# A change to a kernel

A Trainium2 kernel in Tile for eight cores. Each change is traced through the code before it is run; then its result is given, and at the end why.

## The inputs

From the reference program:

~~~python
kernel_name = 'mk_adaln_ffn_d1_seqx_r8_b13512'
~~~

The reference program's inputs, by name, type and shape, before any split over the cores:

~~~text
x: bfloat16 [32, 32, 256]
cond_2048: bfloat16 [32, 256]
L0_cond_coupling: bfloat16 [256, 256]
L0_cond_bias: bfloat16 [256]
L0_ffn_router_w: bfloat16 [256, 32]
L0_ffn_w_gate: bfloat16 [32, 256, 96]
L0_ffn_w_up: bfloat16 [32, 256, 96]
L0_ffn_w_down: bfloat16 [32, 96, 256]
L0_ffn_ws_gate: bfloat16 [256, 512]
L0_ffn_ws_up: bfloat16 [256, 512]
L0_ffn_ws_down: bfloat16 [512, 256]
~~~

## The kernel

This version passes the check below.

~~~python
import concourse.bass as bass
import concourse.tile as tile
from concourse import mybir
from concourse.dve_ops import TENSOR_ADD_SAT
F32 = mybir.dt.float32
BF16 = mybir.dt.bfloat16
ALU = mybir.AluOpType
ACT = mybir.ActivationFunctionType
T, NB, H, NJ = 32, 4, 256, 2
DT, EPS, ALPHA, BETA, CLAMP = 0.01, 0.08, 0.7, 0.8, 20.0
SHARD = ("core_a", "core_b", "hbm")
NE, NI, NS = 32, 96, 512
NK = NE * NI // 128
BOUNDS = (0, 8, 16, 24, 32)
def input_shard_spec():
    return {"x": (SHARD, None, None), "cond_2048": (SHARD, None)}
def linear_coefs():
    c = DT * EPS / 2.0
    b = BETA
    keys = ("pi", "Q", "R2", "R3", "R4")
    def comb(*terms):
        return {k: sum(f * v.get(k, 0.0) for f, v in terms) for k in keys}
    pi, Q, R2, R3, R4 = ({k: 1.0} for k in keys)
    p2 = comb((1 - c * b, pi), (c / 200, Q))
    p3 = comb((1, pi), (c / 200, R2), (-c * b, p2))
    p4 = comb((1, pi), (2 * c / 200, R3), (-2 * c * b, p3))
    w = comb((1 / 3, p2), (2 / 3, p3), ((1 - c * b) / 3, p4), (-1 / 3, pi), (c / 200, R4))
    sd2 = comb((-1, pi))
    sd3 = comb((1, Q), (-1, p2))
    sd4 = comb((1 / 3, Q), (-2 / 3, p3))
    sda = comb((1 / 3, R2), (2 / 3, R3), (-2 / 3, p3), (-1 / 3, p4))
    ps = w["R4"]
    w = {k: (v if k == "pi" else v / ps) for k, v in w.items()}
    for r in (sd2, sd3, sd4, sda):
        r["pi"] *= ps
    return dict(sd2=sd2, sd3=sd3, sd4=sd4, sda=sda, w=w), ps
class Feeder:
    def __init__(self):
        self.q = {"pe": [], "act": [], "dve": [], "pool": [], "sp": []}
        self.now = 0
    def add(self, eng, cost, fn, deps=()):
        item = dict(eng=eng, cost=cost, fn=fn, deps=list(deps), at=None)
        self.q[eng].append(item)
        return item
    LAG = {"pe": dict(act=8, dve=7, pe=0, pool=8), "act": dict(act=1, dve=4, pe=4, pool=4), "dve": dict(act=2, dve=1, pe=2, pool=2),
           "pool": dict(act=4, dve=4, pe=4, pool=1)}
    def ready(self, item, strict):
        for d in item["deps"]:
            if d["at"] is None or (strict and self.now - d["at"] < self.LAG[d["eng"]][item["eng"]]):
                return False
        return True
    def feed(self, eng, budget, tick=1):
        q = self.q[eng]
        i = 0
        while i < len(q):
            if q[i]["cost"] <= budget and self.ready(q[i], True):
                item = q.pop(i)
                item["fn"]()
                item["at"] = self.now
                budget -= item["cost"]
            elif eng == "pe":
                break
            else:
                i += 1
        self.now += tick
    def drain_one(self, eng):
        q = self.q[eng]
        if q and self.ready(q[0], False):
            item = q.pop(0)
            item["fn"]()
            item["at"] = self.now
            return True
        return False
    def drain(self):
        while any(self.q.values()):
            moved = False
            for eng in ("pe", "act", "dve", "pool", "sp"):
                moved = self.drain_one(eng) or moved
            assert moved, {k: len(v) for k, v in self.q.items()}
def kernel(tc, ins, outs):
    nc = tc.nc
    out = outs[0]
    x, cond = ins["x"], ins["cond_2048"]
    coup, bias = ins["L0_cond_coupling"], ins["L0_cond_bias"]
    eng = mybir.EngineType
    LC, PS = linear_coefs()
    PLO, PHI = (-CLAMP - ALPHA / BETA) / PS, (CLAMP - ALPHA / BETA) / PS
    with (
        tc.sbuf_pool(name="const", bufs=1) as cp,
        tc.sbuf_pool(name="work", bufs=3) as wp,
        tc.sbuf_pool(name="ffn", bufs=2) as fp,
        tc.tile_pool(name="dram", bufs=2, space=bass.MemoryType.DRAM) as dp,
    ):
        xt = cp.tile([128, H], BF16, name="xt")
        cb = cp.tile([NB, H], BF16, name="cb")
        bb = cp.tile([1, H], BF16, name="bb")
        cr = cp.tile([128, NJ, H], BF16, name="cr")
        nc.sync.dma_start(out=cb[:], in_=cond[:, :])
        nc.scalar.dma_start(out=cr[:], in_=coup[:, :].rearrange("(j m) k -> m j k", m=128))
        nc.sync.dma_start(out=xt[:], in_=x[:, :, :].rearrange("b t h -> t b h"))
        nc.sync.dma_start(out=bb[:], in_=bias[None, :])
        xtl = cp.tile([32, H], BF16, name="xtl")
        rwb = cp.tile([128, NJ, NE], BF16, name="rwb")
        wg = cp.tile([128, NJ, NE * NI], BF16, name="wg")
        wu = cp.tile([128, NJ, NE * NI], BF16, name="wu")
        wd = cp.tile([128, NK, H], BF16, name="wd")
        sg_w = cp.tile([128, NJ, NS], BF16, name="sg_w")
        su_w = cp.tile([128, NJ, NS], BF16, name="su_w")
        sd_w = cp.tile([128, 4, H], BF16, name="sd_w")
        nc.sync.dma_start(out=rwb[:], in_=ins["L0_ffn_router_w"][:, :].rearrange("(j p) e -> p j e", p=128))
        nc.sync.dma_start(out=sg_w[:], in_=ins["L0_ffn_ws_gate"][:, :].rearrange("(j p) s -> p j s", p=128))
        nc.sync.dma_start(out=su_w[:], in_=ins["L0_ffn_ws_up"][:, :].rearrange("(j p) s -> p j s", p=128))
        for e0 in (0, 16):
            for w, src in ((wg, "L0_ffn_w_gate"), (wu, "L0_ffn_w_up")):
                for j in range(NJ):
                    nc.sync.dma_start(out=w[:, j, e0 * NI:(e0 + 16) * NI].rearrange("p (e i) -> p e i", i=NI),
                                      in_=ins[src][e0:e0 + 16, j * 128:(j + 1) * 128, :].rearrange("e p i -> p e i"))
        for k0 in (0, NK // 2):
            nc.sync.dma_start(out=wd[:, k0:k0 + NK // 2, :],
                              in_=ins["L0_ffn_w_down"][:, :, :].rearrange("e i h -> (e i) h").rearrange("(k p) h -> p k h", p=128)[:, k0:k0 + NK // 2, :])
        nc.sync.dma_start(out=sd_w[:], in_=ins["L0_ffn_ws_down"][:, :].rearrange("(k p) h -> p k h", p=128))
        for th in range(2):
            nc.sync.dma_start(out=xtl[th * 16:th * 16 + 16, :], in_=x[:, BOUNDS[-2] + th * 4:BOUNDS[-2] + th * 4 + 4, :])
        CT = cp.tile([128, NJ, H], BF16, name="CT")
        CT23 = cp.tile([128, NJ, H], BF16, name="CT23")
        CT13 = cp.tile([128, NJ, H], BF16, name="CT13")
        ehat = cp.tile([128, T, 3, NJ, NB], F32, name="ehat")
        qtr = cp.tile([128, NJ, BOUNDS[-2] + 1, NB], F32, name="qtr")
        qft = cp.tile([128, NJ, 32], F32, name="qft")
        yT = cp.tile([128, NJ, T * NB], BF16, name="yT")
        ones = cp.tile([1, 128], BF16, name="ones")
        pb = cp.tile([128, 8], F32, name="pb")
        pi0 = cp.tile([128, 8], F32, name="pi0")
        q0 = cp.tile([128, 8], F32, name="q0")
        warm = cp.tile([128, 1], F32, name="warm")
        ident = cp.tile([128, 128], BF16, name="ident")
        emask = cp.tile([128, 8], BF16, name="emask")
        base = cp.tile([128, 3 * 128], BF16, name="base")
        rep4 = cp.tile([128, 32, 4], BF16, name="rep4")
        sel = cp.tile([128, 3, 128], BF16, name="sel")
        cws = [(cp.tile([32, NE], BF16, name=f"cwz{i}"), cp.tile([128, 8, 32], BF16, name=f"cwm{i}")) for i in range(2)]
        q2s = [cp.tile([128, 2, NJ, 128], BF16, name=f"q2{i}") for i in range(3)]
        zer = cp.tile([128, 32], BF16, name="zer")
        Qxs = [cp.tile([128, 8, 4], F32, name=f"Qx{i}") for i in range(2)]
        KF = [cp.tile([128, 8, 4], F32, name=f"KF{i}") for i in range(5)]
        KT = {}
        with tc.psum_pool(name="scan", bufs=1) as sp, tc.manual_schedule(engines={eng.PE, eng.Activation, eng.DVE, eng.Pool}):
            nc.gpsimd.memset(ident[:], 0.0)
            nc.gpsimd.affine_select(out=ident[:], in_=ident[:], compare_op=ALU.not_equal, fill=1.0,
                                    base=0, pattern=[[-1, 128]], channel_multiplier=1)
            nc.vector.memset(warm[:], 0.0)
            nc.scalar.activation(warm[:], warm[:], ACT.Silu)
            nc.vector.memset(zer[:], 0.0)
            nc.vector.memset(ones[:], 1.0)
            for kf, (U, r) in zip(KF, ((200.0, 1.0), (200.0, 1.0), (200.0, 1.0), (200.0 / 3.0, 1.0 / 3.0), (200.0, 2.0 / 3.0))):
                nc.vector.memset(kf[:], 0.0)
                nc.vector.memset(kf[:, :, 0], -r / (3.0 * U ** 3))
                nc.vector.memset(kf[:, :, 2], r / U)
            for qx in Qxs:
                nc.vector.memset(qx[:], 0.0)
            for key, cols in (("pi", ("sd3", "sd4", "sda", "w")), ("Q", ("sd4", "sda", "w"))):
                kt = KT[key] = cp.tile([128, len(cols), 8], F32, name=f"K{key}")
                for i, col in enumerate(cols):
                    nc.vector.memset(kt[:, i, :], LC[col][key])
            for z, m in cws:
                nc.vector.memset(z[:], 0.0)
                nc.vector.memset(m[:], 0.0)
            for q2 in q2s:
                nc.vector.memset(q2[:], 0.0)
            R = [[sp.tile([128, 512], F32, name=f"R{i}{b}") for b in range(2)] for i in range(2)]
            for i in range(2):
                for b in range(2):
                    nc.tensor.matmul(R[i][b][:, 0:32], lhsT=ident[:], rhs=zer[:], start=True, stop=True)
            pc = sp.tile([128, 16], BF16, name="lgT")
            for j in range(NJ):
                nc.tensor.transpose(pc[:, j * 4:j * 4 + 4], cb[:, j * 128:(j + 1) * 128], ident[0:4, 0:4])
            nc.vector.tensor_scalar_mul(q0[:], pc[:, 0:8], 200.0)
            T0 = wp.tile([128, 8], BF16, name="Tt")
            nc.scalar.activation(T0[:], q0[:], ACT.Tanh, scale=1.0 / 200.0)
            nc.vector.tensor_scalar(pi0[:], pc[:, 0:8], 1.0 / PS, -ALPHA / BETA / PS, op0=ALU.mult, op1=ALU.add)
            for o in (Qxs[0][:, :, 1:4], R[1][0][:, 0:8], R[1][1][:, 0:32].rearrange("p (e c) -> p e c", c=4)[:, :, 1:4]):
                src = q0[:].unsqueeze(2).broadcast_to((128, 8, 3)) if len(o.shape) == 3 else q0[:]
                nc.vector.tensor_scalar(o, src, 200.0 * CLAMP, -200.0 * CLAMP, op0=ALU.min, op1=ALU.max)
            nc.vector.tensor_scalar(pb[:], pi0[:], LC["sd2"]["pi"], -ALPHA / BETA, op0=ALU.mult, op1=ALU.add)
            for jk in range(NJ):
                pT = sp.tile([128, H], BF16, name=f"GU{jk}")
                for jm in range(NJ):
                    nc.tensor.transpose(pT[:, jm * 128:(jm + 1) * 128], cr[:, jm, jk * 128:(jk + 1) * 128], ident[:])
                if jk == 0:
                    nc.vector.tensor_copy(CT[:, jk, :], pT[:])
                else:
                    nc.scalar.copy(CT[:, jk, :], pT[:])
            px = sp.tile([128, NJ, 128], F32, name="O")
            for j in range(NJ):
                nc.tensor.matmul(px[:, j, :], lhsT=xt[:, j * 128:(j + 1) * 128], rhs=ident[:], start=(j == 0), stop=False, skip_group_check=True)
            def add_bias(ta, tb):
                for j in range(NJ):
                    nc.tensor.matmul(px[:, j, ta:tb], lhsT=bb[:, j * 128:(j + 1) * 128], rhs=ones[:, ta:tb], start=False, stop=True, skip_group_check=True)
            add_bias(0, 2 * NB)
            nc.vector.tensor_tensor(KF[0][:, :, 3].rearrange("p (j b) -> p j b", b=NB), px[:, :, 0:NB], pb[:].rearrange("p (j b) -> p j b", b=NB), op=ALU.add)
            def ehat_first(t, c):
                f = 2.0 / 3.0 if c == 1 else 1.0
                nc.vector.tensor_scalar(ehat[:, t, c], px[:, :, t * NB:(t + 1) * NB], f, -f * ALPHA / BETA, op0=ALU.mult, op1=ALU.add)
            for jk in range(NJ):
                nc.scalar.mul(CT23[:, jk, :], CT[:, jk, :], 2.0 / 3.0)
            fd = Feeder()
            def ehat_item(ta, tb, j):
                def f():
                    nc.vector.tensor_scalar_add(ehat[:, ta:tb, 0, j, :], px[:, j, ta * NB:tb * NB].rearrange("p (t b) -> p t b", b=NB), -ALPHA / BETA)
                return f
            i_x = fd.add("pe", 8, lambda: add_bias(2 * NB, 128))
            i_e = [fd.add("dve", 130, ehat_item(ta, tb, j), [i_x]) for ta, tb in ((2, 10), (10, 18), (18, 25), (25, T)) for j in range(NJ)]
            def ehat_part(ta, tb, c):
                def f():
                    nc.scalar.activation(ehat[:, ta:tb, c], ehat[:, ta:tb, 0], ACT.Copy, scale=2.0 / 3.0 if c == 1 else 1.0)
                return f
            def sel_items():
                st = {}
                def rep():
                    nc.gpsimd.tensor_copy(rep4[:], ident[:, 0:4].unsqueeze(1).broadcast_to((128, 32, 4)))
                    nc.gpsimd.memset(emask[:], 1.0)
                def one():
                    nc.gpsimd.memset(base[:], 1.0)
                def cut_e(mul, b0):
                    return lambda: nc.gpsimd.affine_select(out=emask[:], in_=emask[:], compare_op=ALU.is_ge, fill=0.0, base=3 * b0,
                                                           pattern=[[-4 * mul, 8]], channel_multiplier=mul)
                def cut_b(mul, b0):
                    return lambda: nc.gpsimd.affine_select(out=base[:], in_=base[:], compare_op=ALU.is_ge, fill=0.0, base=(NI - 1) * b0,
                                                           pattern=[[mul, 384]], channel_multiplier=-NI * mul)
                def mm(m):
                    def f():
                        if m == 0:
                            st["p"] = sp.tile([128, 384], F32, name="lgT")
                        nc.tensor.matmul(st["p"][:, m * 128:(m + 1) * 128], lhsT=rep4[:].rearrange("p g a -> p (g a)"),
                                         rhs=base[:, m * 128:(m + 1) * 128], start=True, stop=True)
                    return f
                def ev(m):
                    def f():
                        nc.scalar.copy(sel[:, m, :], st["p"][:, m * 128:(m + 1) * 128])
                    return f
                last = [fd.add("pool", 1, f) for f in (rep, one, cut_b(1, 0), cut_b(-1, 1), cut_e(1, 0), cut_e(-1, 1))]
                p = [fd.add("pe", 5, mm(m), last) for m in range(3)]
                for m in range(3):
                    fd.add("act", 200, ev(m), [p[-1]])
            sel_items()
            for ta, tb in ((2, 7), (7, 12), (12, 17), (17, 22), (22, 27), (27, T)):
                for c in (1, 2):
                    fd.add("act", 240, ehat_part(ta, tb, c), i_e if tb > 25 else i_e[0:2] if tb <= 10 else i_e[0:6])
            def route(NT, rows, lgp, cwz, cwm, tl, late=False):
                st = {}
                def mk(name, shape, dt=F32):
                    st[name] = tl(shape, dt, name)
                    return st[name]
                def r_max():
                    nc.vector.max(mk("m8", [32, 8])[rows, :], lgp()[rows, 0:NE])
                def r_nm():
                    nc.vector.tensor_scalar_mul(mk("nm", [32, 1])[rows, :], st["m8"][rows, 0:1], -0.5)
                def r_mk():
                    nc.vector.tensor_scalar(mk("mk", [32, NE])[rows, :], lgp()[rows, 0:NE], st["m8"][rows, 3:4], None, op0=ALU.is_ge)
                def r_th():
                    nc.scalar.activation(mk("th", [32, NE])[rows, :], lgp()[rows, 0:NE], ACT.Tanh, bias=st["nm"][rows, :], scale=0.5)
                def r_dn():
                    nc.vector.tensor_scalar(mk("dn", [32, NE])[rows, :], st["th"][rows, :], -1.0, 1.0, op0=ALU.mult, op1=ALU.add)
                def r_e1():
                    nc.vector.scalar_tensor_tensor(mk("e1", [32, NE])[rows, :], in0=st["th"][rows, :], scalar=1.0, op0=ALU.add, in1=st["mk"][rows, :], op1=ALU.mult)
                def r_dna():
                    nc.scalar.activation(mk("dn", [32, NE])[rows, :], st["th"][rows, :], ACT.Copy, scale=-1.0, bias=1.0)
                def r_nma():
                    nc.scalar.activation(mk("nm", [32, 1])[rows, :], st["m8"][rows, 0:1], ACT.Copy, scale=-0.5)
                def r_rc():
                    nc.vector.reciprocal(mk("rc", [32, NE])[rows, :], st["dn"][rows, :])
                def r_ex():
                    nc.vector.scalar_tensor_tensor(mk("ex", [32, NE])[rows, :], in0=st["th"][rows, :], scalar=1.0, op0=ALU.add, in1=st["rc"][rows, :], op1=ALU.mult)
                def r_ems():
                    nc.vector.scalar_tensor_tensor(mk("em", [32, NE])[rows, :], in0=lgp()[rows, 0:NE], scalar=st["m8"][rows, 3:4], op0=ALU.is_ge,
                                                   in1=st["ex"][rows, :], op1=ALU.mult, accum_out=mk("ss", [32, 1])[rows, :])
                def r_em():
                    nc.vector.tensor_tensor(cwz[rows, :], st["e1"][rows, :], st["rc"][rows, :], op=ALU.mult)
                def r_ss():
                    nc.vector.reduce_sum(mk("ss", [32, 1])[rows, :], cwz[rows, :], axis=mybir.AxisListType.X)
                def r_rs():
                    nc.vector.reciprocal(mk("rs", [32, 1])[rows, :], st["ss"][rows, :])
                def r_cw():
                    nc.scalar.activation(cwz[rows, :], st["em"][rows, :], ACT.Copy, scale=st["rs"][rows, :])
                def r_tr():
                    nc.vector.transpose(mk("cwT", [32, 32], BF16)[:], cwz[:])
                def r_cm():
                    nc.vector.tensor_tensor(cwm[0:32, :, 0:NT], st["cwT"][:, 0:NT].unsqueeze(1).broadcast_to((32, 8, NT)),
                                            emask[0:32, :].unsqueeze(2).broadcast_to((32, 8, NT)), op=ALU.mult)
                if late:
                    return [("dve", r_max), ("dve", r_nm), ("dve", r_mk), ("act", r_th), ("dve", r_dn), ("dve", r_e1), ("dve", r_rc), ("dve", r_em),
                            ("dve", r_tr), ("dve", r_cm), ("dve", r_ss), ("dve", r_rs)], st
                return [("dve", r_max), ("act", r_nma), ("act", r_th), ("act", r_dna), ("dve", r_rc), ("dve", r_ex), ("dve", r_ems),
                        ("dve", r_rs), ("act", r_cw), ("dve", r_tr), ("dve", r_cm)], st
            def mm_logits(dst, q2, part):
                for j in range(NJ):
                    nc.tensor.matmul(dst, lhsT=q2[:, part, j, :], rhs=rwb[:, j, :], start=(part == 0 and j == 0), stop=(part == 1 and j == NJ - 1))
            def mm_bcast(dst, cwm, m, NT):
                nc.tensor.matmul(dst, lhsT=sel[:, m, :], rhs=cwm[:, :, 0:NT], start=True, stop=True)
            def mm_gu(G, U, kind, i, cols, qbc):
                for dst, we, ws in ((G, wg, sg_w), (U, wu, su_w)):
                    for j in range(NJ):
                        w = (we if kind == "e" else ws)[:, j, i * 128:(i + 1) * 128]
                        nc.tensor.matmul(dst[:, cols], lhsT=w, rhs=qbc[j], start=(j == 0), stop=(j == NJ - 1))
            TILES = [("s", k) for k in range(4)] + [("e", 3 * g + m) for m in range(3) for g in range(8)]
            def chunk(c):
                t0, t1 = BOUNDS[c], BOUNDS[c + 1]
                NT = (t1 - t0) * NB
                tok = slice(t0 * NB, t1 * NB)
                rows = slice(0, NT)
                q2 = q2s[c % 2]
                qbc = [q2[:, 0, j, 0:NT] for j in range(NJ)]
                qsrc = qtr[:, :, t0 + 1:t1 + 1, :].rearrange("p j t b -> p j (t b)")
                cwz, cwm = cws[c % 2]
                st = {}
                def conv_hi():
                    nc.scalar.activation(q2[:, 0, :, 0:NT], qsrc, ACT.Copy, scale=1.0 / 200.0)
                def conv_lo():
                    nc.vector.scalar_tensor_tensor(q2[:, 1, :, 0:NT], in0=qsrc, scalar=1.0 / 200.0, op0=ALU.mult, in1=q2[:, 0, :, 0:NT], op1=ALU.subtract)
                i_conv = [fd.add("act", 200, conv_hi)]
                i_lo = fd.add("dve", 130, conv_lo, i_conv)
                def logits():
                    st["lg"] = sp.tile([128, 512], F32, name="lgT")
                    for part in range(2):
                        mm_logits(st["lg"][:, 0:NE], q2, part)
                def bcast(ms):
                    def f():
                        if 0 in ms:
                            st["cbc"] = fp.tile([128, NK * NT], BF16, name="cbc")
                        st["cbp"] = sp.tile([128, 512], F32, name="lgT")
                        for i, m in enumerate(ms):
                            mm_bcast(st["cbp"][:, i * 8 * NT:(i + 1) * 8 * NT], cwm, m, NT)
                    return f
                def bevac(ms):
                    def f():
                        nc.scalar.copy(st["cbc"][:, ms[0] * 8 * NT:(ms[-1] + 1) * 8 * NT], st["cbp"][:, 0:len(ms) * 8 * NT])
                    return f
                NG = 4
                n = len(TILES) // NG
                groups = [TILES[i * n:(i + 1) * n] for i in range(NG)]
                gs = [{} for _ in range(NG)]
                i_cb = []
                downs = []
                def gu(gi, slot):
                    def f():
                        if slot == 0:
                            gs[gi]["GU"] = sp.tile([128, 512], F32, name=f"GU{gi % 2}")
                        mm_gu(gs[gi]["GU"], gs[gi]["GU"][:, 256:512], *groups[gi][slot], slice(slot * NT, (slot + 1) * NT), qbc)
                    return f
                def silu(gi):
                    def f():
                        gs[gi]["sg"] = fp.tile([128, 256], BF16, name="sg", bufs=8)
                        nc.scalar.activation(gs[gi]["sg"][:, 0:n * NT], gs[gi]["GU"][:, 0:n * NT], ACT.Silu)
                    return f
                def cpu(gi):
                    def f():
                        gs[gi]["ub"] = fp.tile([128, 256], BF16, name="ub", bufs=8)
                        nc.scalar.copy(gs[gi]["ub"][:, 0:n * NT], gs[gi]["GU"][:, 256:256 + n * NT])
                    return f
                def mulc(gi, s0, s1):
                    def f():
                        g = gs[gi]
                        if "sc" not in g:
                            g["sc"] = fp.tile([128, 256], BF16, name="sc", bufs=8)
                        k0 = gi * n + s0 - 4
                        nc.vector.tensor_tensor(g["sc"][:, s0 * NT:s1 * NT], g["sg"][:, s0 * NT:s1 * NT],
                                                st["cbc"][:, k0 * NT:(k0 + s1 - s0) * NT], op=ALU.mult)
                    return f
                def mulh(gi, s0, s1):
                    def f():
                        g = gs[gi]
                        if "h" not in g:
                            g["h"] = fp.tile([128, 256], BF16, name="h", bufs=8)
                        src = g["sc"] if groups[gi][s0][0] == "e" else g["sg"]
                        nc.vector.tensor_tensor(g["h"][:, s0 * NT:s1 * NT], src[:, s0 * NT:s1 * NT], g["ub"][:, s0 * NT:s1 * NT], op=ALU.mult)
                    return f
                def down(gi, s0, s1):
                    def f():
                        for slot in range(s0, s1):
                            if gi == 0 and slot == 0:
                                st["O"] = sp.tile([128, NJ, NT], F32, name="O")
                            kind, i = groups[gi][slot]
                            w = wd if kind == "e" else sd_w
                            for j in range(NJ):
                                nc.tensor.matmul(st["O"][:, j, :], lhsT=w[:, i, j * 128:(j + 1) * 128],
                                                 rhs=gs[gi]["h"][:, slot * NT:(slot + 1) * NT],
                                                 start=(gi == 0 and slot == 0 and j == 0), stop=(gi == NG - 1 and slot == n - 1),
                                                 skip_group_check=True)
                    return f
                ig0 = [fd.add("pe", 4, gu(0, s_), i_conv) for s_ in range(3)]
                p = fd.add("pe", 4, logits, [i_lo])
                ig0 += [fd.add("pe", 4, gu(0, s_), i_conv) for s_ in range(3, n)]
                for e_, r in route(NT, rows, lambda: st["lg"], cwz, cwm, lambda sh, dt, nm: fp.tile(sh, dt, name=nm))[0]:
                    p = fd.add(e_, 100 if e_ == "dve" else 150, r, [p])
                i_cw = p
                su = []
                for gi in range(NG):
                    ig = ig0 if gi == 0 else [fd.add("pe", 4, gu(gi, s_), i_conv + (su[gi - 2] if gi >= 2 else [])) for s_ in range(n)]
                    if gi >= 2:
                        ms = ((0, 1), (2,))[gi - 2]
                        prev = fd.add("pe", 6 * len(ms), bcast(ms), [i_cw] + i_cb)
                    su.append([fd.add("act", 50 + 27 * NT * n // 32, silu(gi), ig), fd.add("act", 50 + 27 * NT * n // 32, cpu(gi), ig)])
                    if gi >= 2:
                        i_cb.append(fd.add("act", 50 + 27 * NT * 8 * len(ms) // 32, bevac(ms), [prev]))
                for gi in range(NG):
                    i_s, i_u = su[gi]
                    s0 = 0
                    while s0 < n:
                        kind = groups[gi][s0][0]
                        s1 = s0 + 1
                        while s1 < n and s1 - s0 < 4 and groups[gi][s1][0] == kind:
                            s1 += 1
                        dm = [i_s, i_u]
                        if kind == "e":
                            dm = [fd.add("dve", 130, mulc(gi, s0, s1), [i_s] + (i_cb[0:1] if gi * n + s1 - 4 <= 16 else i_cb)), i_u]
                        ih = fd.add("dve", 130, mulh(gi, s0, s1), dm)
                        for a in range(s0, s1, 2):
                            downs.append((down(gi, a, min(a + 2, s1)), ih))
                        s0 = s1
                for fn, dep in downs:
                    p = fd.add("pe", 4, fn, [dep])
                def evac():
                    nc.scalar.copy(yT[:, :, tok], st["O"][:])
                fd.add("act", 150, evac, [p])
            def A(i):
                return R[i][0][:, 0:8]
            def Dx(i):
                return R[i][1][:, 0:32].rearrange("p (e c) -> p e c", c=4)
            def qslot(t):
                if t <= BOUNDS[-2]:
                    return qtr[:, :, t, :]
                u = t - 1 - BOUNDS[-2]
                c = u // 4 * 16 + u % 4
                return qft[:, :, c:c + 13:4]
            def v3(ap):
                return ap.rearrange("p (j b) -> p j b", b=NB)
            def x3(ap):
                return ap.unsqueeze(2).broadcast_to((128, ap.shape[1], 3))
            def mmT(i, b, Tt, W, lo=0, hi=4):
                for jm, jk in ((0, 0), (1, 0), (0, 1), (1, 1))[lo:hi]:
                    rhs = Tt[:, jk * 4:jk * 4 + 4]
                    o = A(i)[:, jm * 4:jm * 4 + 4] if b == 0 else Dx(i)[:, jm * 4:jm * 4 + 4, 1:4]
                    nc.tensor.matmul(o, lhsT=W[:, jk, jm * 128:(jm + 1) * 128], rhs=rhs if b == 0 else x3(rhs),
                                     start=False, stop=True, skip_group_check=True)
            def mmF(i, b, Fx):
                F = Fx[:, :, 3]
                nc.tensor.matmul(A(i) if b == 0 else Dx(i)[:, :, 1:4], lhsT=ident[:], rhs=F if b == 0 else x3(F),
                                 start=False, stop=True, skip_group_check=True)
            def passes(i, Tt, Fx, W, first, m):
                mmT(i, first, Tt, W)
                mmT(i, 1 - first, Tt, W, 0, m)
                mmF(i, first, Fx)
                mmT(i, 1 - first, Tt, W, m, 4)
                mmF(i, 1 - first, Fx)
            def stt(o, in0, sc, in1):
                nc.vector.scalar_tensor_tensor(o, in0=in0, scalar=sc, op0=ALU.mult, in1=in1, op1=ALU.add)
            def clip(o, src):
                nc.vector.tensor_scalar(o, src, 200.0 * CLAMP, -200.0 * CLAMP, op0=ALU.min, op1=ALU.max)
            def seeds(i, src, sc, add):
                for b in (0, 1):
                    if b == 0:
                        stt(A(i), src[:, :, 1], sc, add)
                    else:
                        stt(Dx(i)[:, :, 1:4], src[:, :, 1:4], sc, x3(add))
            def tanh(src, U):
                Tt = wp.tile([128, 8], BF16, name="Tt")
                nc.scalar.activation(Tt[:], src, ACT.Tanh, scale=1.0 / U)
                return Tt
            def cubic(src, kf):
                Fx = wp.tile([128, 8, 4], BF16, name="Fx")
                nc.vector.tensor_tensor_scan(Fx[:].rearrange("p e c -> p (e c)"), src.rearrange("p e c -> p (e c)"),
                                             kf[:].rearrange("p e c -> p (e c)"), 0.0, ALU.mult, ALU.add)
                return Fx
            def w8(name):
                return wp.tile([128, 8], F32, name=name)
            def l0(t, pi):
                m = wp.tile([128, 4, 8], F32, name="L0")
                nc.gpsimd.tensor_tensor(m[:], KT["pi"][:], pi.unsqueeze(1).broadcast_to((128, 4, 8)), op=ALU.mult)
                nc.gpsimd.tensor_tensor(m[:, 0:3, :], m[:, 0:3, :], ehat[:, t].rearrange("p c j b -> p c (j b)"), op=ALU.add)
                return m
            def l1(Q, L0):
                m = wp.tile([128, 3, 8], F32, name="mQ")
                nc.gpsimd.tensor_tensor(m[:], KT["Q"][:], Q.unsqueeze(1).broadcast_to((128, 3, 8)), op=ALU.mult)
                o = wp.tile([128, 3, 8], F32, name="L1")
                nc.gpsimd.tensor_tensor(o[:], m[:], L0[:, 1:4, :], op=ALU.add)
                return o
            def e1(t):
                return ehat[:, t, 0].rearrange("p j b -> p (j b)")
            L0 = wp.tile([128, 4, 8], F32, name="L0")
            mQ = wp.tile([128, 3, 8], F32, name="mQ")
            L1 = wp.tile([128, 3, 8], F32, name="L1")
            nc.gpsimd.tensor_tensor(L0[:], KT["pi"][:], pi0[:].unsqueeze(1).broadcast_to((128, 4, 8)), op=ALU.mult)
            nc.gpsimd.tensor_tensor(mQ[:], KT["Q"][:], Qxs[0][:, :, 1].unsqueeze(1).broadcast_to((128, 3, 8)), op=ALU.mult)
            nc.gpsimd.tensor_tensor(L1[:], mQ[:], L0[:, 1:4, :], op=ALU.add)
            nc.vector.scalar_tensor_tensor(v3(L0[:, 0, :]), in0=px[:, :, 0:NB], scalar=-ALPHA / BETA, op0=ALU.add, in1=v3(L0[:, 0, :]), op1=ALU.add)
            F1 = cubic(Qxs[0][:], KF[0])
            for c in range(1, 3):
                ehat_first(0, c)
            for t in range(T):
                T1 = T0 if t == 0 else tanh(A(0), 200.0)
                Qx = Qxs[t % 2]
                Q = Qx[:, :, 1]
                if t > 0:
                    q = Dx(0)[:, :, 1:4]
                    clip(Qx[:, :, 1:4], q)
                    clip(A(1), q[:, :, 0])
                    clip(Dx(1)[:, :, 1:4], q)
                    F1 = cubic(Qx[:], KF[t % 2])
                if t > 0:
                    nc.scalar.copy(qslot(t), v3(Q))
                fd.feed("act", 400 if t else 0)
                if t in BOUNDS[1:-1]:
                    chunk(BOUNDS.index(t) - 1)
                if t > 0:
                    L1 = l1(Q, L0)
                fd.feed("dve", 130 if t else 0)
                seeds(0, Qx, LC["sd3"]["Q"], L0[:, 0, :])
                if t == 0:
                    nc.vector.tensor_tensor(L1[:, 0:2, :], L1[:, 0:2, :], ehat[:, 0, 1:3].rearrange("p c j b -> p c (j b)"), op=ALU.add)
                fd.feed("dve", 130)
                passes(1, T1, F1, CT, 0, 2)
                fd.feed("pe", 12 if t else 0)
                T2 = tanh(A(1), 200.0)
                if t == 0:
                    nc.scalar.mul(CT13[:, 0, :], CT[:, 0, :], 1.0 / 3.0)
                fd.feed("act", 500 if t else 0)
                F2 = cubic(Dx(1), KF[2])
                L2 = [w8(f"L2{i}") for i in range(2)]
                stt(L2[0][:], A(1), LC["sda"]["R2"], L1[:, 1, :])
                stt(L2[1][:], A(1), LC["w"]["R2"], L1[:, 2, :])
                stt(Dx(1)[:, :, 1:4], Dx(1)[:, :, 1:4], LC["sd4"]["R2"], x3(L1[:, 0, :]))
                fd.feed("dve", 130, 2)
                stt(A(1), A(1), LC["sd4"]["R2"], L1[:, 0, :])
                if t == 0:
                    for c in range(3):
                        ehat_first(1, c)
                passes(0, T2, F2, CT, 0, 1)
                fd.feed("pe", 11)
                fd.feed("pool", 1, 0)
                T3 = tanh(A(0), 200.0)
                if t == 0:
                    nc.scalar.mul(CT13[:, 1, :], CT[:, 1, :], 1.0 / 3.0)
                fd.feed("act", 500 if t else 0)
                F3 = cubic(Dx(0), KF[4])
                R3 = Dx(0)
                w3 = w8("w3")
                stt(w3[:], A(0), LC["w"]["R3"], L2[1][:])
                stt(Dx(0)[:, :, 1:4], R3[:, :, 1:4], LC["sda"]["R3"], x3(L2[0][:]))
                stt(A(0), A(0), LC["sda"]["R3"], L2[0][:])
                fd.feed("dve", 130, 2)
                passes(1, T3, F3, CT23, 0, 1)
                fd.feed("pe", 4)
                mmT(0, 1, T3, CT23)
                mmF(0, 1, F3)
                mmT(0, 0, T3, CT23)
                T4 = tanh(A(1), 200.0 / 3.0)
                fd.feed("act", 500)
                F4 = cubic(Dx(1), KF[3])
                if t < T - 1:
                    pn = w8("pn")
                    nc.vector.custom_op(TENSOR_ADD_SAT, out=pn[:], in0=Dx(1)[:, :, 1], in1=w3[:], s0=PHI, s1=PLO)
                    fd.feed("dve", 130, 2)
                    stt(KF[(t + 1) % 2][:, :, 3], pn[:], LC["sd2"]["pi"], e1(t + 1))
                    L0 = l0(t + 1, pn[:])
                mmT(0, 1, T4, CT13)
                mmF(0, 0, F3)
                mmF(0, 1, F4)
                mmT(0, 0, T4, CT13)
                mmF(0, 0, F4)
                fd.feed("pe", 13)
            clip(qslot(T), v3(Dx(0)[:, :, 1]))
            print("left", {k: len(v) for k, v in fd.q.items()})
            fd.drain()
            NTE = BOUNDS[-2] * NB
            res1 = cp.tile([128, H], BF16, name="res1")
            for j in range(NJ):
                po = sp.tile([128, 128], BF16, name=f"GU{j}")
                nc.tensor.transpose(po[0:NTE, :], yT[:, j, 0:NTE], ident[:])
                nc.vector.tensor_tensor(res1[0:NTE, j * 128:(j + 1) * 128], po[0:NTE, :], xt[0:NTE, j * 128:(j + 1) * 128], op=ALU.add)
            t0 = BOUNDS[-2]
            NT = (T - t0) * NB
            rows = slice(0, NT)
            q2 = q2s[2]
            nc.vector.tensor_scalar(q2[:, 0, :, 0:NT], qft[:, :, 0:NT], 1.0 / 200.0, None, op0=ALU.mult)
            nc.vector.scalar_tensor_tensor(q2[:, 1, :, 0:NT], in0=qft[:, :, 0:NT], scalar=1.0 / 200.0, op0=ALU.mult, in1=q2[:, 0, :, 0:NT], op1=ALU.subtract)
            qbc = [q2[:, 0, j, 0:NT] for j in range(NJ)]
            lg = sp.tile([128, 512], F32, name="lgT")
            for part in range(2):
                mm_logits(lg[:, 0:NE], q2, part)
            cwz, cwm = cws[1]
            rt, rst = route(NT, rows, lambda: lg, cwz, cwm, lambda sh, dt, nm: fp.tile(sh, dt, name=nm), late=True)
            for _, r in rt:
                r()
            GR = (0, 12, 22, 28)
            banks = [(R[0][0], R[0][1]), (R[1][0], R[1][1]), (sp.tile([128, 512], F32, name="GU0"), sp.tile([128, 512], F32, name="GU1"))]
            cbk = (R[0][0], R[0][1], R[1][0])
            hu = cp.tile([128, len(TILES) * NT], BF16, name="hu")
            hw = cp.tile([128, len(TILES) * NT], BF16, name="hw")
            def tail_gu(gi):
                i0, i1 = GR[gi], GR[gi + 1]
                G, U = banks[gi]
                for i in range(i0, i1):
                    mm_gu(G, U, *TILES[i], slice((i - i0) * NT, (i - i0 + 1) * NT), qbc)
                n = (i1 - i0) * NT
                sg, ub = (fp.tile([128, 512], BF16, name=nm) for nm in ("sgl", "ubl"))
                nc.scalar.activation(sg[:, 0:n], G[:, 0:n], ACT.Silu)
                nc.scalar.copy(ub[:, 0:n], U[:, 0:n])
                nc.vector.tensor_tensor(hu[:, i0 * NT:i1 * NT], sg[:, 0:n], ub[:, 0:n], op=ALU.mult)
            def tail_w(i0, i1):
                m = (i0 - 4) // 8
                c0 = (i0 - 4 - 8 * m) * NT
                nc.vector.tensor_tensor(hw[:, i0 * NT:i1 * NT], hu[:, i0 * NT:i1 * NT], cbk[m][:, c0:c0 + (i1 - i0) * NT], op=ALU.mult)
            def tail_down(dst, src, i0, i1):
                for i in range(i0, i1):
                    w = (wd if TILES[i][0] == "e" else sd_w)[:, TILES[i][1], :]
                    for j in range(NJ):
                        nc.tensor.matmul(dst[:, j * NT:(j + 1) * NT], lhsT=w[:, j * 128:(j + 1) * 128], rhs=src[:, i * NT:(i + 1) * NT],
                                         start=(i == i0 and j == 0 and i0 in (0, 4)), stop=True, skip_group_check=True)
            def tail_bc(m):
                mm_bcast(cbk[m][:, 0:8 * NT], cwm, m, NT)
            tail_gu(0)
            tail_gu(1)
            tail_bc(0)
            tail_w(4, 12)
            tail_bc(1)
            tail_gu(2)
            tail_bc(2)
            tail_w(12, 20)
            Os = sp.tile([128, 512], F32, name="lgT")
            tail_down(Os, hu, 0, 4)
            ys, yr = (cp.tile([128, NJ * NT], BF16, name=nm) for nm in ("ys", "yr"))
            nc.scalar.copy(ys[:], Os[:, 0:NJ * NT])
            O = sp.tile([128, 512], F32, name="O")
            tail_down(O, hw, 4, 12)
            tail_w(20, 22)
            tail_w(22, 28)
            tail_down(O, hw, 12, 20)
            tail_down(O, hw, 20, 22)
            nc.scalar.copy(yr[:], O[:, 0:NJ * NT])
            Zs, Zr = R[1][1], banks[2][0]
            xs = cp.tile([32, H], F32, name="xs")
            for j in range(NJ):
                nc.tensor.matmul(Zs[0:NT, j * 128:(j + 1) * 128], lhsT=ys[:, j * NT:(j + 1) * NT], rhs=ident[:], start=(j == 0), stop=True, skip_group_check=True)
            nc.vector.tensor_tensor(xs[0:NT, :], Zs[0:NT, 0:H], xtl[0:NT, :], op=ALU.add)
            for i in range(22, 28):
                nc.tensor.matmul(Zr[0:NT, 0:H], lhsT=hw[:, i * NT:(i + 1) * NT], rhs=wd[:, TILES[i][1], :], start=(i == 22), stop=True, skip_group_check=True)
            for j in range(NJ):
                nc.tensor.matmul(Zr[0:NT, j * 128:(j + 1) * 128], lhsT=yr[:, j * NT:(j + 1) * NT], rhs=ident[:], start=False, stop=True, skip_group_check=True)
            res2 = cp.tile([32, H], BF16, name="res2")
            nc.vector.scalar_tensor_tensor(res2[0:NT, :], in0=Zr[0:NT, 0:H], scalar=rst["rs"][rows, :], op0=ALU.mult, in1=xs[0:NT, :], op1=ALU.add)
        every1 = cp.tile([NTE, 8, H], BF16, name="every1")
        every2 = cp.tile([128, 2, H], BF16, name="every2")
        for every, src, pat, sizes in ((every1, res1[0:NTE, :], "R p f -> S p R f", None), (every2, res2[:], "R (u p) f -> S (R p) u f", dict(u=2))):
            with tc.collective(replica_groups=[list(range(8))], shared_outs=[every[:]], sems=1) as cc:
                (recv,) = cc.sems
                inc = cc.remote_dma_broadcast_einops(every[:], src, remote_sem=recv, repeat=pat, sizes=sizes)
                cc.wait_inc(recv, inc, acquire=[every[:]])
            if every is every1:
                for b in range(NB):
                    nc.sync.dma_start(out=out[:, 0:t0, :].rearrange("(r b) t h -> b t r h", b=NB)[b], in_=every[b::NB])
            else:
                for u in range(2):
                    e = (nc.sync, nc.scalar)[u]
                    e.dma_start(out=out[:, t0 + u * 4:t0 + u * 4 + 4, :], in_=every[:, u, :])
~~~

## The check

Each version is built for the chip and then run in the instruction-level simulator with its race detector on. The run must end, and the outputs must be finite and agree with the reference within bounds. A version can fail by a data race, a semaphore race, a deadlock, NaN or inf, wrong values, a read of memory that it has not written, or a refusal by the build. The simulator fills memory that was never written with NaN and refuses most reads of bytes that still belong to an earlier tile. Tile gives a tile its slot at its first write; tiles of one tag take their slots in the order in which the code first writes them, while other ready work may be reordered; a deadlock over slots is found when the kernel is built.

## Change 1, to the kernel above

~~~diff
--- before.py
+++ after.py
@@ -535,7 +535,7 @@
                     for c in range(3):
                         ehat_first(1, c)
                 passes(0, T2, F2, CT, 0, 1)
-                fd.feed("pe", 11)
+                fd.feed("pe", 11 if t else 0)
                 fd.feed("pool", 1, 0)
                 T3 = tanh(A(0), 200.0)
                 if t == 0:
~~~

### Trace

1. The diff has one hunk. In the scan loop, `fd.feed("pe", 11)` after `passes(0, T2, F2, CT, 0, 1)` becomes `fd.feed("pe", 11 if t else 0)`. It alters only the PE budget of that feed at t=0. The items it can move are the head of the PE queue, `i_x` (cost 8, `add_bias(2*NB, 128)` on `px`, tag "O"), and whatever depends on it: the `i_e` items and the `ehat_part` items, which write `ehat`. No tag, shape or semaphore changes.

2. Clock. `feed` adds its tick whatever the budget. One trip ticks: act 1, dve 1, dve 1, pe 1, act 1, dve 2, pe 1, pool 0, act 1, dve 2, pe 1, act 1, dve 2, pe 1, a total of 16. At t=0 the PE feeds stand at now = 3, 7, 11 and 15, with budgets 0, formerly 11 and now 0, 4, and 13.

3. When is `i_x` issued? Before the change, at now=7, since 8 <= 11. After it, now=7 has budget 0. At now=11 the budget 4 is below 8 and `elif eng == "pe": break` stops the loop. At now=15, 8 <= 13, so `item["at"]` is 15. The remaining 5 covers the cost of `mm(0)`, but its pool deps are fed one per trip, so it does not go out.

4. Do the bias matmuls at the end of t=0 upset PSUM? They accumulate into columns 8 to 127 of both halves of `px`, already written by the group that began with `start=(j == 0)`. Between now=7 and now=15 the readers of `px` are `ehat_first(1, c)`, in columns 4 to 7, which `add_bias(0, 2 * NB)` completed earlier. The later issue is harmless to those reads.

5. When do the `i_e` items go out? They need `now - at >= 7`, from `LAG["pe"]["dve"]`, so now >= 22. The DVE feeds of t=1 stand at 17, 18, 21, 25 and 29. At 21 the difference is 6, one short. With cost 130 and budget 130, one item goes per feed: `i_e[0]` (t 2 to 9, j=0) at 25 and `i_e[1]` (j=1) at 29. Before the change they went at 17 and 18.

6. Is component 0 of step 2 in time? At t=1 the feed at 29 precedes `stt(KF[(t + 1) % 2][:, :, 3], pn[:], LC["sd2"]["pi"], e1(t + 1))`, which reads `ehat[:, 2, 0]`. Both j halves are already in program order before it, so this read closes with the feed just above it.

7. Are components 1 and 2 in time? Their writers are `ehat_part(2, 7, c)`, queued on act with deps `i_e[0:2]` and a dve-to-act lag of 2. The act feeds of t=1 stand at 16, 20, 24 and 28. `i_e[1]` has `at` None at all four, so `ready` returns False each time. The next act feed is at now=32, in t=2. Before the change, the feed at 20 met 20-18=2 and its 500 budget took both 240-cost items.

8. Who reads them first? Immediately after the `stt` at t=1, `L0 = l0(t + 1, pn[:])` executes `nc.gpsimd.tensor_tensor(m[:, 0:3, :], m[:, 0:3, :], ehat[:, t]...)` with its own t=2, covering all three components. Does anything else write `ehat[:, 2, 1:3]`? `ehat_first` is called only for t=0 and t=1, and no memset of `ehat` exists. Dependencies follow code order, so the later ACT write becomes a write after read and cannot supply the value.

9. What are those bytes? `ehat` is a uniquely named tile of the bufs=1 const pool, partly written by `ehat_first`, so its slot is live and belongs to no earlier tile. The unwritten columns hold the NaN fill. The add gives NaN in `L0[:, 1:3, :]`; at t=2 `l1` carries it into `L1`, then into `L2`, `Dx(1)` and `A(1)`.

10. Remaining places: at t=1 the PE head `mm(0)` still waits for six pool items, so PE order is otherwise intact, and the queues can still drain.

11. Weighing: the emission order is fixed in Python, so the unwritten read is certain on every schedule. It is a read of unwritten bytes that shows itself as NaN entering the scan at the Pool add of t=1, and no earlier fault was found. The forecast is failure through NaN, with a reported unwritten read as the nearest alternative label.

Verdict before the run: it produces NaN or inf (chance of passing: 3 in 100).

### Result

The version read memory that it had not written, or went out of bounds.

~~~text
concourse.bass_interp.WorkerFailure: Worker process crashed during simulation: 1 (exit code 1), 2 (exit code 1), 4 (exit code 1), 5 (exit code 1), 6 (exit code 1), 7 (exit code 1), 8 (exit code 1)
Worker 1 raised RuntimeError: Attempt to read data for sbuf tensor ehat_140 (id: 21) accessed memory that's partially uninitialized
(The other workers' errors are in this exception's `raised`, and on stderr.)
~~~

## Trying a fix

Step 8 names the read: in `l0(2)`, the Pool add reads `ehat[:, 2]`, whose components 1 and 2 step 7 leaves unwritten, hence `ehat_140` "partially uninitialized". A repair must issue `i_x` by now=11; the t=0 feed there suffices with budget 8, and the changed feed stays.

~~~diff
--- before.py
+++ after.py
@@ -550,5 +550,5 @@
                 fd.feed("dve", 130, 2)
                 passes(1, T3, F3, CT23, 0, 1)
-                fd.feed("pe", 4)
+                fd.feed("pe", 4 if t else 8)
                 mmT(0, 1, T3, CT23)
                 mmF(0, 1, F3)
~~~

`i_x` goes out at now=11, so `i_e[0]` and `i_e[1]` follow at 18 and 21. The act feed at 24 meets the lag of 2, and its budget of 500 takes both 240-cost `ehat_part(2, 7, c)` items before `l0(2)`. Later `i_e` items end at 41, well ahead of their readers. The bias matmuls now sit between the matmuls of the third and fourth stages but touch only `px`, so the risk is small. Chance of passing: 95 in 100.

The patched version passed the check.

The run agrees with the count: the PE feed at now=11, with budget 8 at t=0, gets both parts written before `l0(2)`. The patched version was not run on a chip. The bias matmuls do not sit between the third and fourth stages: that feed stands inside the third stage, between `passes(1, T3, F3, CT23, 0, 1)` and `mmT(0, 1, T3, CT23)`. They still touch only `px`. The patch cures the fault and keeps the changed line. `i_x` goes out four ticks later than before the change, and four ticks earlier than in the failed version. "A repair must issue `i_x` by now=11" is too strong: writing all components of t=2 outside the queue would serve too.

## Why change 1 failed

The deciding rule is Tile's: it takes dependencies in code order, so a writer emitted after the reader is only a write after read. Before the change the budget of 11 at now=7 covered `i_x`'s cost of 8, and both parts went at the act feed at 20. A chip would be harmed too: the add would take whatever the bytes held (not run).

The trace in hindsight. The failure was foreseen, but the predicted form was not: NaN was forecast, and the simulator stopped at the read. Steps 7 and 8 decided it. The recounted clock, lags and budgets hold. Step 4 misplaces `ehat_first(1, c)`: the code emits it ahead of the PE feed at now=7, so no reader of `px` stands between the old place of `i_x` and the one at now=15; its conclusion, that the later issue is harmless to those reads, stands.

Step 9, "The add gives NaN in `L0[:, 1:3, :]`", is false for this check: the read itself is refused, so no NaN reaches `L1`. Step 11, "shows itself as NaN entering the scan", falls with it. The result settles that doubt between the two forms. The patched version passed, and no second fault showed.

To carry over. When a feed budget in a hand-made emission queue shrinks, recompute when the head item, its lagged dependents and their dependents go out, and compare that with the first fixed-place read of every component they write. Here the read of bytes that no emitted instruction had written was refused at the read, before any NaN could spread.
